# A change to a kernel

A Trainium2 kernel in raw Bass. Each change is traced through the code before it is run; then its result is given, and at the end why.

## The inputs

From the reference program:

~~~python
kernel_name = 'mk_decoder_preln_d1_seqx_r4_0e5453'
~~~

The reference program's inputs, by name, type and shape:

~~~text
x: float32 [8, 512, 256]
ctx_1024: float32 [8, 512, 256]
L0_attn_W_A: float32 [16, 256]
L0_attn_W_V: float32 [256, 256]
L0_attn_W_O: float32 [256, 256]
L0_attn_b_O: float32 [256]
L0_xattn_WK: float32 [256, 256]
L0_xattn_WV: float32 [256, 256]
L0_xattn_WQ: float32 [256, 256]
L0_ffn_router_w: float32 [256, 16]
L0_ffn_wg_r: float32 [16, 256, 64]
L0_ffn_wu_r: float32 [16, 256, 64]
L0_ffn_wd_r: float32 [16, 64, 256]
L0_ffn_wg_s: float32 [2, 256, 128]
L0_ffn_wu_s: float32 [2, 256, 128]
L0_ffn_wd_s: float32 [2, 128, 256]
~~~

## The kernel

This version passes the check below. Parts that the changes do not touch are left out, as marked.

~~~python
from contextlib import ExitStack
import concourse.bass as bass
from concourse import mybir
P = 128
ALU = mybir.AluOpType
ACT = mybir.ActivationFunctionType
AX = mybir.AxisListType
F32 = mybir.dt.float32
F16 = mybir.dt.float16
BF16 = mybir.dt.bfloat16
U32 = mybir.dt.uint32
I32 = mybir.dt.int32
B, S, E = 8, 512, 256
H, D = 16, 16
NE, MR = 16, 64
C = S // P
K2 = E // P
NSH = 2
PAIRS = NE * MR // P
MID = NSH + PAIRS
# ... lines 21 to 24 left out
SLOTS = 3
X_H = 256.0
X_W = 64.0
# ... lines 28 to 30 left out
X_QK = 1024.0
X_Q = 256.0
X_VX = 16.0
# ... lines 34 to 42 stand in the diff
    def at(self, n, count):
        return n * self.per_round + (count + self.before)
# ... lines 45 to 50 left out
        self.ready, self.taken = Signal(ready, n, n), Signal(taken, n, n)
    def bank(self, use):
        return self.banks[self.order.index(use) % 2]
    def is_ready(self, it, use):
        return self.ready.at(it, self.order.index(use) + 1)
    def was_ready(self, it, use):
        return self.ready.at(it, self.order.index(use) + 1 - len(self.order))
    def is_taken(self, it, use):
        return self.taken.at(it, self.order.index(use) + 1)
    def is_free(self, it, use):
        return self.taken.at(it, self.order.index(use) - 1)
    def reach(self, eng, signal, it, use=None):
        key = (id(eng), signal is self.ready)
        at = self.reached.get(key, 0)
# ... lines 65 to 72 left out
    def take(self, dve, it, use):
        self.reach(dve, self.taken, it, use)
# ... lines 75 to 77 left out
def three_passes(pe, out, stationary, moving, start, stop, **kw):
    pe.matmul(out, stationary[0], moving[0], start=start, stop=False, **kw)
    pe.matmul(out, stationary[0], moving[1], start=False, stop=False, **kw)
    return pe.matmul(out, stationary[1], moving[0], start=False, stop=stop, **kw)
def decoder_layer(nc, x, ctxT, wa, wv, wo, bo, wq, wk, wvx, rw, gu_s, wd_s, gu_r, wd_r, out):
    with ExitStack() as ctx:
        def sb(name, shape, dt=F32):
            return ctx.enter_context(nc.sbuf_tensor(name, shape, dt))
        def bank(name, shape=(P, 512), dt=F32):
            return ctx.enter_context(nc.psum_tensor(name, list(shape), dt))
        def sem(name):
            return ctx.enter_context(nc.semaphore(name))
        def sig(name, per_batch, before=0):
            return Signal(sem(name), per_batch, before)
# ... lines 92 to 99 stand in the diff
        w_gu = sb("w_gu", [P, 2, K2, 2 * MID * P], F16)
        w_d = sb("w_d", [P, 2, MID, E], F16)
# ... lines 102 to 109 left out
        b_o = sb("b_o", [P, E])
# ... lines 111 to 123 left out
        cT_in = sb("cT_in", [P, K2, S])
        cT = sb("cT", [P, 2, K2, S], F16)
        mix = sb("mix", [P, C, E])
        mixT = sb("mixT", [P, 2, K2, S], F16)
        vx = sb("vx", [P, 2, C, E], F16)
        qT = sb("qT", [P, 2, K2, S], F16)
        x_res = sb("x_res", [P, C, E])
        h2 = sb("h2", [P, C, E])
        h2T = sb("h2T", [P, 2, K2, S], F16)
# ... lines 133 to 138 left out
        probT = sb("probT", [P, 2, 2, S], F16)
        h3 = sb("h3", [P, C, E])
        x_out = sb("x_out", [P, C, E])
        h3T = sb("h3T", [P, 2, K2, S], F16)
        logit = sb("logit", [P, C, NE])
# ... lines 144 to 160 left out
        mid = sb("mid", [P, 2, SLOTS, S], F16)
# ... lines 162 to 165 left out
        loads = [
            ("wa", wa, w_a, K2, H),
            ("wv", wv, w_v, K2, E),
            ("wq", wq, w_q, K2, E),
            ("wk", wk, w_k, K2, E),
            ("wvx", wvx, w_vx, K2, E),
# ... lines 172 to 179 left out
        EARLY, MIDDLE = names.index("wk") + 1, names.index("rw")
        borrowed = {"gu_s": (x_out, 0), "wd_s": (h3, 0), "wo": (h3, 2), "wvx": (x_res, 0)}
        stage = sb("stage", [P, sum(k * n for name, _, _, k, n in loads if name not in borrowed)])
        staged, at = {}, 0
        for name, _, _, k, n in loads:
# ... lines 185 to 187 left out
            else:
                flat = stage[:, at:at + k * n]
# ... lines 190 to 200 stand in the diff
        w_lo = sem("w_lo")
        qk_product = sem("qk_product")
        qk_hi = sem("qk_hi")
        qk_lo = sem("qk_lo")
        const_made = sem("const_made")
        pads_stored = sem("pads_stored")
# ... lines 207 to 213 stand in the diff
        stats_done = [sig(f"stats_done{n}", 1) for n in range(3)]
        aggr_done = [sig(f"aggr_done{n}", 1) for n in range(3)]
        eps_added = [sig(f"eps_added{n}", 1) for n in range(3)]
        rstd_done = [sig(f"rstd_done{n}", 1) for n in range(3)]
# ... lines 218 to 224 stand in the diff
        mixT_hi = sig("mixT_hi", 2)
        z_maxed = sig("z_maxed", 2)
        z_exped = sig("z_exped", 1)
# ... lines 228 to 239 stand in the diff
        prob_scaled = sig("prob_scaled", C)
# ... lines 241 to 256 left out
        y_taken = sig("y_taken", 1, 2)
        def hold(eng, signal, value):
            eng.wait_ge(signal.sem, value)
            eng.sem_inc(held[eng.engine], 1)
        def backwards(row):
            return row.rearrange("p (c t) -> p c t", t=P)[:, :, ::-1]
        def parts(t, *index):
            return [t[(slice(None), a, *index)] for a in range(2)]
        def iterations(eng, iteration, start=1):
# ... lines 266 to 269 left out
            with eng.Fori(2, B - 1) as it:
                iteration(it, True, True, True, True)
# ... lines 272 to 277 stand in the diff
            def load_x(b):
# ... lines 279 to 298 stand in the diff
                    sp.dma_start(z_dram[it, :, PAD:ZROW].rearrange("(a h) s -> h a s", a=2),
                                 z_parts[:]).then_inc(z_stored.sem, 16)
                if d:
                    sp.wait_ge(turned.taken.sem, turned.is_taken(it, "combT"))
                    sp.dma_start(comb_dram, combT[:]).then_inc(comb_stored.sem, 16)
                    sp.wait_ge(comb_stored.sem, comb_stored.at(it - 2, 16))
                    for at in range(0, PAIRS, PAIRS // 2):
                        for g in range(2):
                            rows_of = bass.AP(comb_dram.tensor, comb_dram.offset + (2 * at + g) * S,
# ... lines 308 to 313 stand in the diff
                        sp.wait_ge(pads_stored, 16)
                    if m:
                        sp.wait_ge(mix_ready.sem, mix_ready.at(it - 1, 2))
                    for a in range(2):
# ... lines 318 to 327 stand in the diff
            iteration(0, True, False, False, True)
            iteration(1, True, True, False, True)
            sp.wait_ge(w_lo, len(loads))
# ... lines 331 to 333 left out
        def _(pool):
# ... lines 335 to 344 left out
            pool.tensor_copy(expert_no[:], expert_no_i[:]).then_inc(const_made, 1)
# ... lines 346 to 352 stand in the diff
                hold(pool, aggr_done[n], aggr_done[n].at(b, 1))
                pool.tensor_scalar(var_eps[n][:], mean_var[n][:, :, 1], EPS, X_H ** -2, ALU.add,
                                   ALU.mult).then_inc(eps_added[n].sem, 1)
                pool.wait_ge(eps_added[n].sem, eps_added[n].at(b, 1))
                pool.tensor_tensor(rstd[n][:], var_eps[n][:], minus_half[:], ALU.pow).then_inc(rstd_done[n].sem, 1)
            def part_mid(b, j):
                pool.wait_ge(mid_hi.sem, mid_hi.at(b, j + 1))
                pool.tensor_tensor(mid[:, 1, j % SLOTS], gated[:, j % SLOTS], mid[:, 0, j % SLOTS],
                                   ALU.subtract).then_inc(mid_split.sem, 1)
            def add_bias(b):
                pool.wait_ge(bo_loaded, 16)
# ... lines 364 to 375 stand in the diff
                    hold(pool, score.taken, score.is_taken(it, "z"))
                    pool.tensor_scalar(z_norm[:], z_exp[:], z_rsum[:], X_Z, ALU.mult, ALU.mult)\
# ... lines 378 to 388 left out
                if f and m:
                    pool.wait_ge(rows.taken.sem, rows.is_taken(it, "o2"))
                    add_bias(it)
# ... lines 392 to 402 stand in the diff
        @block.scalar
        def _(act):
            act.sem_inc(mix_taken.sem, 2)
            act.sem_inc(y_stored.sem, 16)
            def part_weights(some):
                for n in some:
                    name, _, dst, _, _ = loads[n]
# ... lines 410 to 416 left out
            def part_turned(it, b, dst, hi, use, scale=1.0, reverse=False):
                for k in range(K2):
                    act.wait_ge(turned.ready.sem, turned.is_ready(it, f"{use}.{k}"))
                    src = turned.bank(f"{use}.{k}")[:]
                    act.activation(dst[:, 0, k], backwards(src) if reverse else src, ACT.Copy,
                                   scale=scale).then_inc(hi.sem, 1)
            def take_mix(b, g):
                act.wait_ge(mix_ready.sem, mix_ready.at(b, g + 1))
                act.activation(mix[:, :, P * g:P * g + P].rearrange("p c (h d) -> p h c d", d=D),
                               wide[:, g].rearrange("p (h c d) -> p h c d", c=C, d=D),
                               ACT.Copy, scale=X_MIX / (X_Z * X_V)).then_inc(mix_taken.sem, 1)
            def part_values(it, b, c):
# ... lines 429 to 443 stand in the diff
                act.activation(prob[:, c % 2, 0:n], score.bank(f"s{c}")[:, 0:n], ACT.Exp, bias=s_bias[:, c:c + 1],
                               scale=1 / (X_Q * X_H), accum_out=s_sum[:, c:c + 1]).then_inc(prob_ready.sem, 1)
            def part_prob(it, b, c):
                act.wait_ge(turned.ready.sem, turned.is_ready(it, f"pt{c}"))
                n = P * (c + 1)
                act.activation(probT[:, 0, c % 2, 0:n], turned.bank(f"pt{c}")[:, 0:n], ACT.Copy,
                               scale=X_P).then_inc(probT_hi.sem, 1)
            def tanh(it, b, j):
                act.wait_ge(mid_split.sem, mid_split.at(b, j + 1 - SLOTS))
                act.wait_ge(score.ready.sem, score.is_ready(it, f"g{j}"))
                act.activation(gated[:, j % SLOTS], score.bank(f"g{j}")[:], ACT.Tanh,
                               scale=0.5 / (X_H * X_W)).then_inc(tanh_done.sem, 1)
            def part_mid(b, j):
# ... lines 457 to 466 stand in the diff
                    act.wait_ge(shifted.sem, shifted.at(it - 2, 2))
                    act.activation(e2[:], e2_in[:], ACT.Exp).then_inc(l_exped.sem, 1)
                    act.activation(l_exp[:], l_shift[:], ACT.Exp).then_inc(l_exped.sem, 1)
                if m:
# ... lines 471 to 506 stand in the diff
                    part_mid(it - 2, MID - 1)
                if n:
                    part_turned(it, it + 1, h1T, h1T_hi, "h1", reverse=True)
            part_weights(range(EARLY))
# ... lines 511 to 516 stand in the diff
        @block.vector
        def _(dve):
            turned.begin(dve, turned.taken, "h1.0")
            for banks in (score, rows):
# ... lines 521 to 527 stand in the diff
                    name, _, dst, _, _ = loads[n]
                    dve.wait_ge(w_hi, n + 1)
                    dve.scalar_tensor_tensor(dst[:, 1], staged[name], X_W, dst[:, 0], ALU.mult,
                                             ALU.subtract).then_inc(w_lo, 1)
# ... lines 532 to 536 left out
            def statistics(n, src, blocks):
                for c in blocks:
                    last = dve.bn_stats(stats[n][:, c], src[:, c])
                return last
# ... lines 541 to 554 left out
            def part_turned(it, b, dst, hi, use, reverse=False):
                for k in range(K2):
                    turned.take(dve, it, f"{use}.{k}")
                    dve.wait_ge(hi.sem, hi.at(b, k + 1))
                    src = turned.bank(f"{use}.{k}")[:]
                    dve.tensor_tensor(dst[:, 1, k], backwards(src) if reverse else src, dst[:, 0, k],
                                      ALU.subtract).then_inc(turned.taken.sem, 1)
            def part_values(it, b, c):
                rows.take(dve, it, f"v{c}")
                dve.wait_ge(val_hi.sem, val_hi.at(b, c // 2 + 1))
# ... lines 565 to 576 stand in the diff
                dve.reduce_max(s_nmax[:, c:c + 1], score.bank(f"s{c}")[:, 0:P * (c + 1)], AX.X,
# ... lines 578 to 581 left out
            def score_sum(it, b, c):
                dve.wait_ge(prob_ready.sem, prob_ready.at(b, c + 1))
                dve.tensor_scalar(s_scaled[:, c:c + 1], s_sum[:, c:c + 1], X_P * X_VX, None,
                                  ALU.mult).then_inc(prob_scaled.sem, 1)
                dve.wait_ge(prob_scaled.sem, prob_scaled.at(b, c + 1))
                dve.reciprocal(s_rsum[:, c:c + 1], s_scaled[:, c:c + 1]).then_inc(score.taken.sem, 1)
            def part_prob(it, b, c):
                turned.take(dve, it, f"pt{c}")
                dve.wait_ge(probT_hi.sem, probT_hi.at(b, c + 1))
                n = P * (c + 1)
                dve.scalar_tensor_tensor(probT[:, 1, c % 2, 0:n], turned.bank(f"pt{c}")[:, 0:n], X_P,
                                         probT[:, 0, c % 2, 0:n], ALU.mult, ALU.subtract).then_inc(turned.taken.sem, 1)
            def attended(it, c):
                rows.take(dve, it, f"p{c}")
                dve.wait_ge(score.taken.sem, score.is_taken(it, f"s{c}"))
                dve.wait_ge(rows.ready.sem, rows.is_ready(it, f"p{c}"))
                dve.scalar_tensor_tensor(x_res[:, c], rows.bank(f"p{c}")[:, 0:E], s_rsum[:, c:c + 1], x_res[:, c],
                                         ALU.mult, ALU.add).then_inc(rows.taken.sem, 1)
# ... lines 600 to 619 left out
                dve.wait_ge(rows.ready.sem, rows.is_ready(it, "logit"))
                dve.tensor_scalar(logit[:], rows.bank("logit")[:, 0:C * NE].rearrange("p (c e) -> p c e", c=C),
                                  1 / (X_H * X_W), None, ALU.mult).then_inc(rows.taken.sem, 1)
# ... lines 623 to 654 left out
            def take_comb(it):
                turned.take(dve, it, "combT")
                dve.wait_ge(turned.ready.sem, turned.is_ready(it, "combT"))
                dve.tensor_copy(combT[:], turned.bank("combT")[0:NE, :]).then_inc(turned.taken.sem, 1)
            def x_statistics(b):
# ... lines 660 to 665 stand in the diff
                    dve.reduce_max(z_nmax[:], score.bank("z")[0:H, :], AX.X, negate=True).then_inc(z_maxed.sem, 1)
                    dve.wait_ge(z_maxed.sem, z_maxed.at(it, 1))
                    dve.tensor_scalar(z_bias[:], z_nmax[:], D ** -0.5 / (X_H * X_W), None,
                                      ALU.mult).then_inc(z_maxed.sem, 1)
                if d:
                    route(it, it - 2)
                    if not m:
                        score.take(dve, it, "g0")
                        rows.take(dve, it, "u0")
# ... lines 675 to 680 stand in the diff
                    part_values(it, it, 0)
                if m:
# ... lines 683 to 690 stand in the diff
                        rows.take(dve, it, f"o{c}")
                        dve.wait_ge(rows.ready.sem, rows.is_ready(it, f"o{c}"))
                        dve.scalar_tensor_tensor(x_res[:, c:c + 2],
                                                 rows.bank(f"o{c}")[:].rearrange("p (c e) -> p c e", c=2),
                                                 1 / (X_MIX * X_W), x_bo[:, c:c + 2], ALU.mult,
                                                 ALU.add).then_inc(rows.taken.sem, 1)
# ... lines 697 to 747 stand in the diff
                if n:
# ... lines 749 to 771 left out
        def _(pe):
# ... lines 773 to 779 stand in the diff
                    turned.fill(pe, it, f"{use}.{k}")
# ... lines 781 to 784 left out
            def project(it, use, src, w):
                rows.fill(pe, it, use)
                for c in range(2):
                    at = P * (int(use[-1]) + c)
                    for k in range(K2):
# ... lines 790 to 795 stand in the diff
                    pe.wait_ge(rows.taken.sem, rows.is_taken(it - 1, "v2"))
                    pe.wait_ge(y_taken.sem, y_taken.at(b, -1))
# ... lines 798 to 814 left out
            def turn_probs(it, b, c):
                turned.fill(pe, it, f"pt{c}")
                pe.wait_ge(prob_ready.sem, prob_ready.at(b, c + 1))
                for t in range(c + 1):
                    last = pe.transpose(turned.bank(f"pt{c}")[:, P * t:P * t + P], prob[:, c % 2, P * t:P * t + P],
                                        ident[:])
                last.then_inc(turned.ready.sem, 1)
            def attend(it, c):
                rows.fill(pe, it, f"p{c}")
                pe.wait_ge(turned.taken.sem, turned.is_taken(it, f"pt{c}"))
                for t in range(c + 1):
                    last = three_passes(pe, rows.bank(f"p{c}")[:, 0:E], parts(probT, c % 2, slice(P * t, P * t + P)),
                                        parts(vx, t, slice(None)), start=(t == 0), stop=(t == c))
                last.then_inc(rows.ready.sem, 1)
# ... lines 829 to 836 left out
            def turn_comb(it):
                turned.fill(pe, it, "combT")
                pe.wait_ge(weighed.sem, weighed.at(it - 2, 8))
                for c in range(C):
                    last = pe.transpose(turned.bank("combT")[0:NE, P * c:P * c + P], comb[:, c], ident[:])
                last.then_inc(turned.ready.sem, 1)
            def down(b, j):
                pe.wait_ge(mid_split.sem, mid_split.at(b, j + 1))
                for c in range(C):
                    last = three_passes(pe, wide[:, c // 2, E * (c % 2):E * (c % 2) + E],
                                        parts(mid, j % SLOTS, slice(P * c, P * c + P)), parts(w_d, j, slice(None)),
                                        start=(j == 0 and c % 2 == 0), stop=(j == MID - 1), skip_group_check=True)
# ... lines 849 to 854 stand in the diff
# ... lines 855 to 860 left out
                if f:
                    score.fill(pe, it, "z")
                    pe.wait_ge(turned.taken.sem, turned.is_taken(it - 1, "h1.1"))
                    for k in range(K2):
# ... lines 865 to 871 stand in the diff
                    project(it, "v0", h1T, w_v)
                if m:
                    pe.wait_ge(mix_taken.sem, mix_taken.at(it - 1, 2))
# ... lines 875 to 927 stand in the diff
# ... lines 928 to 930 left out
                if n:
                    pe.wait_ge(h_ready[0].sem, h_ready[0].at(it + 1, 1))
# ... lines 933 to 938 stand in the diff
            turn(-1, "h1", h1)
            turned.reach(pe, turned.ready, -1)
            pe.wait_ge(w_lo, EARLY)
            for n in range(K2):
                for k in range(K2):
# ... lines 944 to 952 stand in the diff
# ... lines 953 to 989 left out
~~~

## The check

Each version is built for the chip and then run in the instruction-level simulator with its race detector on. The run must end, and the outputs must be finite and agree with the reference within bounds. A version can fail by a data race, a semaphore race, a deadlock, NaN or inf, wrong values, a read of memory that it has not written, or a refusal by the build. The simulator fills memory that was never written with NaN and refuses most reads of bytes that still belong to an earlier tile.

## Change 1, to the kernel above

~~~diff
--- before.py
+++ after.py
@@ -34,9 +34,13 @@
 X_P = 4096.0
 X_MID = 16.0
 TURNED = ["mix.0", "mix.1", "combT", "h2.0", "h2.1", "pt0", "pt1", "pt2", "pt3", "h3.0", "h3.1", "h1.0", "h1.1", "none"]
-SCORE = ["z", "g0", "g1", "s0", "s1", "g2", "s2", "g3", "s3", "g4", "g5", "g6", "g7", "g8", "g9", "none"]
-ROWS = (["logit", "v0", "v2", "x0", "o0", "o2", "x2", "u0", "u1", "u2", "u3", "p0", "u4", "p1", "u5", "p2"]
-        + ["u6", "p3", "u7", "u8", "u9", "none"])
+SCORE = ["z", "g0", "g1", "g2", "s0", "s1", "g3", "s2", "g4", "s3", "g5", "g6", "g7", "g8", "g9", "none"]
+ROWS = (["logit", "v0", "v2", "u0", "o0", "o2", "u1", "u2", "u3", "u4", "p0", "u5", "p1", "u6", "p2", "u7"]
+        + ["p3", "u8", "u9", "none"])
+AHEAD = 3
+CONTEXT_AT = {3: ((4, (0, 1)),), 4: ((4, (2, 3)),), 5: ((5, (0, 1)),), 6: ((5, (2, 3)),),
+              7: ((6, (0, 1, 2, 3)),), 8: ((7, (0, 1, 2, 3)),)}
+UNITS = 4
 class Signal:
     def __init__(self, sem, per_round, before=0):
         self.sem, self.per_round, self.before = sem, per_round, before
@@ -92,8 +96,8 @@
         w_a = sb("w_a", [P, 2, K2, H], F16)
         w_v = sb("w_v", [P, 2, K2, E], F16)
         w_o = sb("w_o", [P, 2, K2, E], F16)
-        w_q = sb("w_q", [P, 2, K2, E], F16)
-        w_k = sb("w_k", [P, 2, K2, E], F16)
+        w_q_k = sb("w_q_k", [P, 2, 2, K2, E], F16)
+        w_q, w_k = w_q_k[:, 0], w_q_k[:, 1]
         w_qk = sb("w_qk", [P, 2, K2, E], F16)
         w_vx = sb("w_vx", [P, 2, K2, E], F16)
         w_r = sb("w_r", [P, 2, K2, NE], F16)
@@ -190,11 +194,23 @@
                 at += k * n
             staged[name] = flat.rearrange("p (k n) -> p k n", k=k)
         comb_rows = stage[:, 0:PAIRS * S].rearrange("p (q s) -> p q s", q=PAIRS)
+        cT_ins = [cT_in[:], mid[:].rearrange("p a j s -> p (a j s)").bitcast(F32)[:, 0:K2 * S]
+                  .rearrange("p (k s) -> p k s", k=K2)]
+        cTs = [cT[:], w_q_k[:].rearrange("p w a k e -> p (w a k e)").rearrange("p (a k s) -> p a k s", a=2, k=K2)]
+        pairs = [(qT[:], vx[:]), (mixT[:], probT[:].rearrange("p a n (k e) -> p a (n k) e", e=E)),
+                 (h2T[:], h3T[:].rearrange("p a k (n e) -> p a (k n) e", e=E))]
+        for n in range(3):
+            q_v = [stage[:, 1024 * (2 * n + i):1024 * (2 * n + i + 1)].bitcast(F16) for i in range(2)]
+            pairs.append((q_v[0].rearrange("p (a k s) -> p a k s", a=2, k=K2),
+                          q_v[1].rearrange("p (a c e) -> p a c e", a=2, c=C)))
+        pairs += [pairs[3], pairs[4]]
         turned = Banks(TURNED, [bank(f"turned{k}") for k in range(2)], sem("turned_ready"), sem("turned_taken"))
         score = Banks(SCORE, [bank(f"score{k}") for k in range(2)], sem("score_ready"), sem("score_taken"))
         rows = Banks(ROWS, [bank(f"rows{k}") for k in range(2)], sem("rows_ready"), sem("rows_taken"))
         wide = bank("wide", [P, 2, 512])
         comb_dram = nc.dram_tensor("comb_scratch", [NE, S], F32, kind="Internal").ap()
+        q_dram = nc.dram_tensor("q_scratch", [B, P, 2 * K2 * S], F16, kind="Internal").ap()
+        v_dram = nc.dram_tensor("v_scratch", [B, P, 2 * C * E], F16, kind="Internal").ap()
         z_dram = nc.dram_tensor("z_scratch", [B, 2 * H, ZROW], F16, kind="Internal").ap()
         w_loaded = [sem(f"loaded_{n}") for n, *_ in loads]
         w_hi = sem("w_hi")
@@ -207,7 +223,9 @@
         bo_loaded = sem("bo_loaded")
         held = {eng.engine: sem(f"held_{n}") for n, eng in (("dve", nc.vector), ("pool", nc.gpsimd))}
         x_loaded = sig("x_loaded", 16)
-        c_loaded = sig("c_loaded", 16)
+        c_loaded = [sem(f"c_loaded{n}") for n in range(2)]
+        ctx_stored = [sem(f"ctx_stored{n}") for n in range(B)]
+        ctx_loaded = sig("ctx_loaded", 32)
         z_stored = sig("z_stored", 16)
         toep_loaded = sig("toep_loaded", 32)
         y_stored = sig("y_stored", 16, 16)
@@ -218,7 +236,10 @@
         h_ready = [sig(f"h_ready{n}", 1, 1) for n in range(3)]
         x_biased = sig("x_biased", 1, 1)
         c_hi = sig("c_hi", K2)
-        c_split = sig("c_split", K2, K2)
+        c_split = sig("c_split", K2)
+        ctx_ready = sig("ctx_ready", UNITS)
+        ctx_hi = sig("ctx_hi", UNITS)
+        ctx_taken = sig("ctx_taken", UNITS)
         h1T_hi = sig("h1T_hi", 2)
         h2T_hi = sig("h2T_hi", 2)
         h3T_hi = sig("h3T_hi", 2)
@@ -228,12 +249,8 @@
         z_scaled = sig("z_scaled", 2)
         z_split = sig("z_split", 1)
         val_hi = sig("val_hi", C // 2)
-        vx_hi = sig("vx_hi", C // 2)
         mix_ready = sig("mix_ready", 2)
         mix_taken = sig("mix_taken", 2, 2)
-        q_ready = sig("q_ready", 2, 2)
-        q_hi = sig("q_hi", 2)
-        q_split = sig("q_split", 2, 2)
         row_max = sig("row_max", C)
         score_maxed = sig("score_maxed", C)
         prob_ready = sig("prob_ready", C)
@@ -272,6 +289,10 @@
             iteration(B - 1, True, True, True, False)
             iteration(B, False, True, True, False)
             iteration(B + 1, False, False, True, False)
+        def context_unit(n, u, half):
+            if u < K2:
+                return pairs[n][0][:, half, u], X_Q / X_QK
+            return (pairs[n][1][:, half, 2 * (u - K2):2 * (u - K2) + 2].rearrange("p c e -> p (c e)"), X_VX / X_W)
         block = ctx.enter_context(nc.Block())
         @block.sync
         def _(sp):
@@ -279,20 +300,31 @@
                 sp.wait_ge(h_ready[0].sem, h_ready[0].at(b, 0))
                 sp.wait_ge(x_biased.sem, x_biased.at(b, 0))
                 sp.dma_start(x_in[:], x[b].rearrange("(c p) e -> p c e", p=P)).then_inc(x_loaded.sem, 16)
-            def load_context(b):
-                sp.wait_ge(c_split.sem, c_split.at(b, 0))
-                sp.dma_start(cT_in[:], ctxT[b].rearrange("(k p) s -> p k s", p=P)).then_inc(c_loaded.sem, 16)
+            def load_context(n):
+                if n >= 2:
+                    sp.wait_ge(c_split.sem, c_split.at(n - 2, K2))
+                sp.dma_start(cT_ins[n % 2], ctxT[n].rearrange("(k p) s -> p k s", p=P)).then_inc(c_loaded[n % 2], 16)
+            def store_context(n):
+                sp.wait_ge(ctx_taken.sem, ctx_taken.at(n, UNITS))
+                for dram, buf, inner in ((q_dram, pairs[n][0], "p a k s -> p (a k s)"),
+                                         (v_dram, pairs[n][1], "p a c e -> p (a c e)")):
+                    sp.dma_start(dram[n], buf.rearrange(inner)).then_inc(ctx_stored[n], 16)
+            def fetch_context(it, b):
+                sp.wait_ge(rows.ready.sem, rows.is_ready(it, "p3"))
+                sp.dma_start(qT[:].rearrange("p a k s -> p (a k s)"), q_dram[b]).then_inc(ctx_loaded.sem, 16)
+                sp.dma_start(vx[:].rearrange("p a c e -> p (a c e)"), v_dram[b]).then_inc(ctx_loaded.sem, 16)
             load_x(0)
             for n, (name, src, _, _, _) in enumerate(loads):
-                if n == MIDDLE:
+                sp.dma_start(staged[name], src.rearrange("(k p) n -> p k n", p=P)).then_inc(w_loaded[n], 16)
+                if name == "wk":
+                    load_context(0)
+                    sp.dma_start(b_o[:], bo.partition_broadcast(P)).then_inc(bo_loaded, 16)
+                if name == "wo":
                     sp.wait_ge(const_made, 1)
                     sp.dma_start(z_dram.rearrange("b r s -> (b r) s")[:, 0:PAD].rearrange("(n p) s -> p n s", p=P),
                                  zeros16[:]).then_inc(pads_stored, 16)
-                    load_x(1)
-                sp.dma_start(staged[name], src.rearrange("(k p) n -> p k n", p=P)).then_inc(w_loaded[n], 16)
-                if name == "wk":
-                    sp.dma_start(b_o[:], bo.partition_broadcast(P)).then_inc(bo_loaded, 16)
-                    load_context(0)
+            load_context(1)
+            load_x(1)
             def iteration(it, f, m, d, n):
                 if f:
                     sp.wait_ge(z_split.sem, z_split.at(it, 1))
@@ -308,6 +340,8 @@
                                               [[0, MR], [2 * S, PAIRS // 2], [1, S]])
                             sp.dma_start(comb_rows[MR * g:MR * g + MR, at:at + PAIRS // 2], rows_of)\
                                 .then_inc(comb_loaded[2 * at // PAIRS].sem, 16)
+                if f and m and not d:
+                    store_context(2)
                 if f:
                     sp.wait_ge(z_stored.sem, z_stored.at(it, 16))
                     if not m:
@@ -318,10 +352,21 @@
                         src = z_dram[it, a * H:(a + 1) * H, PAD - P + 1:ZROW]
                         skewed = bass.AP(src.tensor, src.offset, [[1, P], [ZROW, H], [1, S]])
                         sp.dma_start(toep[:, a], skewed).then_inc(toep_loaded.sem, 16)
-                if n:
-                    if m:
-                        load_x(it + 1)
-                    load_context(it + 1)
+                if f and not m:
+                    load_context(2)
+                    load_context(3)
+                    store_context(1)
+                if n and m:
+                    load_x(it + 1)
+                if f and m and not d:
+                    for k in range(4, B):
+                        load_context(k)
+                        store_context(k - 1)
+                    store_context(B - 1)
+                    for k in range(1, B):
+                        sp.wait_ge(ctx_stored[k], 32)
+                if f and m:
+                    fetch_context(it, it)
                 if d:
                     sp.wait_ge(y_taken.sem, y_taken.at(it - 2, 1))
                     sp.dma_start(out[it - 2].rearrange("(c p) e -> p c e", p=P), x_out[:]).then_inc(y_stored.sem, 16)
@@ -346,7 +391,6 @@
             pool.wait_ge(const_made, 8)
             pool.tensor_copy(ident16[:], ident[:]).then_inc(const_made, 1)
             pool.sem_inc(x_biased.sem, 1)
-            pool.sem_inc(c_split.sem, K2)
             pool.sem_inc(x_kept.sem, 1)
             pool.sem_inc(mid_split.sem, MID)
             def reciprocal_deviation(b, n):
@@ -364,12 +408,17 @@
                 for c in range(C):
                     last = pool.tensor_tensor(x_bo[:, c], x_in[:, c], b_o[:], ALU.add)
                 last.then_inc(x_biased.sem, 1)
-            def part_context_columns(b, k):
-                pool.wait_ge(c_hi.sem, c_hi.at(b, k + 1))
-                pool.tensor_tensor(cT[:, 1, k], cT_in[:, k], cT[:, 0, k], ALU.subtract).then_inc(c_split.sem, 1)
+            def part_context_columns(n):
+                for k in range(K2):
+                    pool.wait_ge(c_hi.sem, c_hi.at(n, k + 1))
+                    pool.tensor_tensor(cTs[n % 2][:, 1, k], cT_ins[n % 2][:, k], cTs[n % 2][:, 0, k],
+                                       ALU.subtract).then_inc(c_split.sem, 1)
             def iteration(it, f, m, d, n):
+                first = f and m and not d
                 if f and not m:
                     add_bias(it)
+                if first:
+                    part_context_columns(2)
                 if f:
                     if m:
                         pool.wait_ge(z_stored.sem, z_stored.at(it, 0))
@@ -392,11 +441,13 @@
                 for j in range(MID):
                     if d:
                         part_mid(it - 2, j)
-                    if f and j in (2, 3):
-                        part_context_columns(it, j - 2)
-                    if n and j == (4 if d else 1):
+                    if f and not m and j in (0, 2):
+                        part_context_columns(j // 2)
+                    if first and j in (0, 2, 4, 7, 9):
+                        part_context_columns({0: 3, 2: 4, 4: 5, 7: 6, 9: 7}[j])
+                    if n and j == (4 if d else 5 if m else 1):
                         reciprocal_deviation(it + 1, 0)
-                    if m and j == 5:
+                    if m and j == (8 if first else 5):
                         reciprocal_deviation(it - 1, 2)
             reciprocal_deviation(0, 0)
             iterations(pool, iteration, 0)
@@ -429,15 +480,19 @@
                 act.wait_ge(rows.ready.sem, rows.is_ready(it, f"v{c}"))
                 act.activation(val[:, 0, c:c + 2].rearrange("p c e -> p (c e)"), rows.bank(f"v{c}")[:], ACT.Copy,
                                scale=X_V / (X_H * X_W)).then_inc(val_hi.sem, 1)
-            def part_context(it, b, c):
-                act.wait_ge(rows.ready.sem, rows.is_ready(it, f"x{c}"))
-                act.activation(vx[:, 0, c:c + 2].rearrange("p c e -> p (c e)"), rows.bank(f"x{c}")[:], ACT.Copy,
-                               scale=X_VX / X_W).then_inc(vx_hi.sem, 1)
-            def part_context_columns(b):
-                act.wait_ge(c_loaded.sem, c_loaded.at(b, 16))
-                act.wait_ge(q_ready.sem, q_ready.at(b, 0))
+            def part_context_columns(n):
+                act.wait_ge(c_loaded[n % 2], 16 * (n // 2 + 1))
+                if n >= 2:
+                    act.wait_ge(ctx_ready.sem, ctx_ready.at(n - 2, UNITS))
                 for k in range(K2):
-                    act.activation(cT[:, 0, k], cT_in[:, k], ACT.Copy).then_inc(c_hi.sem, 1)
+                    act.activation(cTs[n % 2][:, 0, k], cT_ins[n % 2][:, k], ACT.Copy).then_inc(c_hi.sem, 1)
+            def part_context(n, units):
+                if n >= 6 and 0 in units:
+                    act.wait_ge(ctx_stored[n - 3], 32)
+                for u in units:
+                    act.wait_ge(ctx_ready.sem, ctx_ready.at(n, u + 1))
+                    dst, scale = context_unit(n, u, 0)
+                    act.activation(dst, wide[:, u % 2], ACT.Copy, scale=scale).then_inc(ctx_hi.sem, 1)
             def exp_scores(it, b, c):
                 act.wait_ge(score_maxed.sem, score_maxed.at(b, c + 1))
                 n = P * (c + 1)
@@ -457,10 +512,17 @@
                 act.wait_ge(gated_done.sem, gated_done.at(b, j + 1))
                 act.activation(mid[:, 0, j % SLOTS], gated[:, j % SLOTS], ACT.Copy).then_inc(mid_hi.sem, 1)
             def iteration(it, f, m, d, n):
+                first = f and m and not d
+                if first:
+                    part_context_columns(2)
+                    part_context(1, range(UNITS))
                 if f:
                     act.wait_ge(z_maxed.sem, z_maxed.at(it, 2))
                     act.activation(z_exp[:], backwards(score.bank("z")[0:H, :]), ACT.Exp, bias=z_bias[:],
                                    scale=D ** -0.5 / (X_H * X_W), accum_out=z_sum[:]).then_inc(z_exped.sem, 1)
+                if first:
+                    part_context_columns(3)
+                    part_context(2, range(UNITS))
                 if m:
                     take_mix(it - 1, 0)
                 if d:
@@ -471,36 +533,43 @@
                     take_mix(it - 1, 1)
                 if f:
                     part_values(it, it, 0)
+                if first:
+                    act.wait_ge(ctx_stored[1], 32)
                 if m:
                     part_turned(it, it - 1, mixT, mixT_hi, "mix")
                 if f:
                     part_values(it, it, 2)
-                if m:
-                    part_context(it, it - 1, 0)
-                    part_context(it, it - 1, 2)
-                    for k in range(K2):
-                        act.wait_ge(q_ready.sem, q_ready.at(it - 1, k + 1))
-                        act.activation(qT[:, 0, k], wide[:, k], ACT.Copy, scale=X_Q / X_QK).then_inc(q_hi.sem, 1)
-                if d:
-                    tanh(it, it - 2, 0)
+                if f and not m:
+                    part_context_columns(1)
+                    part_context(0, range(UNITS))
+                for j in range(AHEAD):
+                    if d:
+                        tanh(it, it - 2, j)
+                        if j:
+                            part_mid(it - 2, j - 1)
+                if first:
+                    act.wait_ge(w_lo, len(loads))
+                    part_context_columns(4)
+                    part_context(3, range(UNITS))
+                    part_context_columns(5)
+                    act.wait_ge(ctx_stored[2], 32)
                 if m:
                     part_turned(it, it - 1, h2T, h2T_hi, "h2")
-                if d:
-                    tanh(it, it - 2, 1)
-                    part_mid(it - 2, 0)
-                if m:
                     exp_scores(it, it - 1, 0)
                     exp_scores(it, it - 1, 1)
-                for j in range(2, MID):
+                for j in range(AHEAD, MID):
                     if d:
                         tanh(it, it - 2, j)
                         part_mid(it - 2, j - 1)
-                    if m and j < C + 2:
-                        part_prob(it, it - 1, j - 2)
-                        if j < C:
-                            exp_scores(it, it - 1, j)
-                    if f and j == 3:
-                        part_context_columns(it)
+                    if m and j < C + AHEAD:
+                        part_prob(it, it - 1, j - AHEAD)
+                        if j - 1 < C:
+                            exp_scores(it, it - 1, j - 1)
+                    if first and j in CONTEXT_AT:
+                        for k, units in CONTEXT_AT[j]:
+                            part_context(k, units)
+                            if units[-1] == UNITS - 1 and k + 2 < B:
+                                part_context_columns(k + 2)
                 if m:
                     part_turned(it, it - 1, h3T, h3T_hi, "h3")
                 if d:
@@ -511,6 +580,7 @@
             part_turned(-1, 0, h1T, h1T_hi, "h1", reverse=True)
             part_product()
             part_weights(range(EARLY, MIDDLE))
+            part_context_columns(0)
             iteration(0, True, False, False, True)
             part_weights(range(MIDDLE, len(loads)))
             iterations(act, iteration)
@@ -521,7 +591,6 @@
                 dve.sem_inc(banks.taken.sem, len(banks.order))
             for n in range(3):
                 dve.sem_inc(h_ready[n].sem, 1)
-            dve.sem_inc(q_split.sem, 2)
             dve.sem_inc(y_taken.sem, 2)
             def part_weights(some):
                 for n in some:
@@ -565,12 +634,13 @@
                 dve.scalar_tensor_tensor(val[:, 1, c:c + 2].rearrange("p c e -> p (c e)"), rows.bank(f"v{c}")[:],
                                          X_V / (X_H * X_W), val[:, 0, c:c + 2].rearrange("p c e -> p (c e)"),
                                          ALU.mult, ALU.subtract).then_inc(rows.taken.sem, 1)
-            def part_context(it, b, c):
-                rows.take(dve, it, f"x{c}")
-                dve.wait_ge(vx_hi.sem, vx_hi.at(b, c // 2 + 1))
-                dve.scalar_tensor_tensor(vx[:, 1, c:c + 2].rearrange("p c e -> p (c e)"), rows.bank(f"x{c}")[:],
-                                         X_VX / X_W, vx[:, 0, c:c + 2].rearrange("p c e -> p (c e)"),
-                                         ALU.mult, ALU.subtract).then_inc(rows.taken.sem, 1)
+            def part_context(n, units):
+                for u in units:
+                    dve.wait_ge(ctx_hi.sem, ctx_hi.at(n, u + 1))
+                    hi, scale = context_unit(n, u, 0)
+                    lo, _ = context_unit(n, u, 1)
+                    dve.scalar_tensor_tensor(lo, wide[:, u % 2], scale, hi, ALU.mult,
+                                             ALU.subtract).then_inc(ctx_taken.sem, 1)
             def score_max(it, b, c):
                 score.take(dve, it, f"s{c}")
                 dve.wait_ge(score.ready.sem, score.is_ready(it, f"s{c}"))
@@ -660,6 +730,9 @@
                 dve.wait_ge(x_loaded.sem, x_loaded.at(b, 16))
                 aggregate(b, 0, statistics(0, x_in, range(C)))
             def iteration(it, f, m, d, n):
+                first = f and m and not d
+                if first:
+                    part_context(1, range(UNITS))
                 if f:
                     score.take(dve, it, "z")
                     dve.wait_ge(score.ready.sem, score.is_ready(it, "z"))
@@ -675,6 +748,8 @@
                 if f:
                     dve.wait_ge(z_exped.sem, z_exped.at(it, 1))
                     dve.reciprocal(z_rsum[:], z_sum[:]).then_inc(score.taken.sem, 1)
+                if first:
+                    part_context(2, range(UNITS))
                 if d:
                     weigh(it - 2)
                 if f:
@@ -683,8 +758,13 @@
                     part_turned(it, it - 1, mixT, mixT_hi, "mix")
                 if f:
                     part_values(it, it, 2)
-                if m:
-                    part_context(it, it - 1, 0)
+                if f and not m:
+                    part_context(0, range(UNITS))
+                if d and m:
+                    take_comb(it)
+                if d:
+                    gate(it, it - 2, 0)
+                if m:
                     dve.wait_ge(x_biased.sem, x_biased.at(it - 1, 1))
                     dve.wait_ge(x_kept.sem, x_kept.at(it - 2, 1))
                     for c in range(0, C, 2):
@@ -697,51 +777,52 @@
                         hold(dve, rows.taken, rows.is_taken(it, f"o{c}"))
                         last = statistics(1, x_res, range(c, c + 2))
                     aggregate(it - 1, 1, last)
-                    part_context(it, it - 1, 2)
-                    if d:
-                        take_comb(it)
-                    for k in range(K2):
-                        dve.wait_ge(q_hi.sem, q_hi.at(it - 1, k + 1))
-                        dve.scalar_tensor_tensor(qT[:, 1, k], wide[:, k], X_Q / X_QK, qT[:, 0, k], ALU.mult,
-                                                 ALU.subtract).then_inc(q_split.sem, 1)
+                if d and not m:
+                    take_comb(it)
+                if d:
+                    gate(it, it - 2, 1)
+                if first:
+                    part_context(3, (0, 1))
+                if m:
                     normalise(it - 1, it, 1, x_res, h2)
-                if d:
-                    gate(it, it - 2, 0)
-                    if not m:
-                        take_comb(it)
+                if first:
+                    part_context(3, (2, 3))
+                if d:
+                    gate(it, it - 2, 2)
                 if m:
                     part_turned(it, it - 1, h2T, h2T_hi, "h2")
-                if d:
-                    gate(it, it - 2, 1)
-                if m:
                     for c in range(2):
                         score_max(it, it - 1, c)
                         score_sum(it, it - 1, c)
-                for j in range(2, MID):
+                for j in range(AHEAD, MID):
                     if d:
                         gate(it, it - 2, j)
                     if m:
-                        if not d and j - 2 < C:
-                            part_prob(it, it - 1, j - 2)
-                        if 0 <= j - 3 < C:
-                            attended(it, j - 3)
-                        if 0 <= j - 4 < C - 1:
-                            hold(dve, rows.taken, rows.is_taken(it, f"p{j - 4}"))
-                            statistics(2, x_res, [j - 4])
-                        if d and j - 2 < C:
-                            part_prob(it, it - 1, j - 2)
-                        if j < C:
-                            score_max(it, it - 1, j)
-                            score_sum(it, it - 1, j)
-                        if j == 6:
+                        at = j - AHEAD
+                        if not d and at < C:
+                            part_prob(it, it - 1, at)
+                        if 0 <= at - 1 < C:
+                            attended(it, at - 1)
+                        if 0 <= at - 2 < C - 1:
+                            hold(dve, rows.taken, rows.is_taken(it, f"p{at - 2}"))
+                            statistics(2, x_res, [at - 2])
+                        if d and at < C:
+                            part_prob(it, it - 1, at)
+                        if j - 1 < C:
+                            score_max(it, it - 1, j - 1)
+                            score_sum(it, it - 1, j - 1)
+                        if at == C:
                             hold(dve, rows.taken, rows.is_taken(it, "p3"))
                             aggregate(it - 1, 2, statistics(2, x_res, [C - 1]))
-                        if j == 7:
+                        if at == C + 1:
                             normalise(it - 1, it, 2, x_res, h3)
+                    if first and j in CONTEXT_AT:
+                        for k, units in CONTEXT_AT[j]:
+                            part_context(k, units)
                     if n:
                         if j == 5:
                             x_statistics(it + 1)
-                        if j == 8:
+                        if j == MID - 1:
                             normalise(it + 1, it, 0, x_in, h1)
                 if m:
                     part_turned(it, it - 1, h3T, h3T_hi, "h3")
@@ -773,7 +854,6 @@
             turned.begin(pe, turned.ready, "h1.0")
             for banks in (score, rows):
                 pe.sem_inc(banks.ready.sem, len(banks.order))
-            pe.sem_inc(q_ready.sem, 2)
             pe.wait_ge(const_made, 9)
             def turn(it, use, src):
                 for k in range(K2):
@@ -790,6 +870,26 @@
                         last = three_passes(pe, rows.bank(use)[:, E * c:E * c + E], parts(src, k, slice(at, at + P)),
                                             parts(w, k, slice(None)), start=(k == 0), stop=(k == K2 - 1))
                 last.then_inc(rows.ready.sem, 1)
+            def context(n, units):
+                if 0 in units:
+                    pe.wait_ge(c_split.sem, c_split.at(n, K2))
+                for u in units:
+                    if ctx_taken.at(n, u - 1) > 0:
+                        pe.wait_ge(ctx_taken.sem, ctx_taken.at(n, u - 1))
+                    for c in range(2):
+                        for k in range(K2):
+                            if u < K2:
+                                if c:
+                                    continue
+                                last = three_passes(pe, wide[:, u], parts(w_qk, k, slice(P * u, P * u + P)),
+                                                    parts(cTs[n % 2], k, slice(None)), start=(k == 0),
+                                                    stop=(k == K2 - 1))
+                            else:
+                                at = P * (2 * (u - K2) + c)
+                                last = three_passes(pe, wide[:, u % 2, E * c:E * c + E],
+                                                    parts(cTs[n % 2], k, slice(at, at + P)),
+                                                    parts(w_vx, k, slice(None)), start=(k == 0), stop=(k == K2 - 1))
+                    last.then_inc(ctx_ready.sem, 1)
             def toeplitz(it, b, g):
                 if g == 0:
                     pe.wait_ge(toep_loaded.sem, toep_loaded.at(b, 32))
@@ -849,6 +949,7 @@
                 if j == MID - 1:
                     last.then_inc(y_ready.sem, 1)
             def iteration(it, f, m, d, n):
+                first = f and m and not d
                 if d:
                     rows.fill(pe, it, "logit")
                     pe.wait_ge(turned.taken.sem, turned.is_taken(it - 1, "h3.1"))
@@ -865,7 +966,10 @@
                         last = three_passes(pe, score.bank("z")[0:H, :], parts(w_a, k, slice(None)),
                                             parts(h1T, k, slice(None)), start=(k == 0), stop=(k == K2 - 1))
                     last.then_inc(score.ready.sem, 1)
-                if m:
+                if first:
+                    context(2, range(UNITS))
+                if m:
+                    pe.wait_ge(ctx_taken.sem, ctx_taken.at(2 if first else B - 1, UNITS))
                     toeplitz(it, it - 1, 0)
                     toeplitz(it, it - 1, 1)
                 if f:
@@ -875,53 +979,60 @@
                     turn(it, "mix", mix)
                 if f:
                     project(it, "v2", h1T, w_v)
-                if m:
-                    pe.wait_ge(c_split.sem, c_split.at(it - 1, K2))
-                    project(it, "x0", cT, w_vx)
+                if f and not m:
+                    context(0, range(UNITS))
+                if d and m:
+                    turn_comb(it)
+                if d:
+                    gate_up(it, 0)
+                if m:
                     pe.wait_ge(turned.taken.sem, turned.is_taken(it, "mix.1"))
                     project(it, "o0", mixT, w_o)
                     project(it, "o2", mixT, w_o)
-                    project(it, "x2", cT, w_vx)
-                    if d:
-                        turn_comb(it)
-                    for h in range(K2):
-                        for k in range(K2):
-                            last = three_passes(pe, wide[:, h], parts(w_qk, k, slice(P * h, P * h + P)),
-                                                parts(cT, k, slice(None)), start=(k == 0), stop=(k == K2 - 1))
-                        last.then_inc(q_ready.sem, 1)
-                if d:
-                    gate_up(it, 0)
-                    if not m:
-                        turn_comb(it)
+                if d and not m:
+                    turn_comb(it)
+                if d:
+                    gate_up(it, 1)
+                if d and m:
+                    down(it - 2, 0)
+                if d:
+                    gate_up(it, 2)
+                if d and not m:
+                    pe.wait_ge(y_taken.sem, y_taken.at(it - 2, 0))
+                    down(it - 2, 0)
+                if first:
+                    context(3, range(UNITS))
                 if m:
                     pe.wait_ge(h_ready[1].sem, h_ready[1].at(it - 1, 1))
                     turn(it, "h2", h2)
-                if d:
-                    gate_up(it, 1)
-                if m:
-                    pe.wait_ge(q_split.sem, q_split.at(it - 1, 2))
+                if d and m:
+                    down(it - 2, 1)
+                if m:
+                    pe.wait_ge(ctx_loaded.sem, ctx_loaded.at(it - 1, 0))
+                    if first:
+                        pe.wait_ge(ctx_taken.sem, ctx_taken.at(0, UNITS))
                     pe.wait_ge(turned.taken.sem, turned.is_taken(it, "h2.1"))
                     scores(it, 0)
                     scores(it, 1)
-                if d and m:
-                    down(it - 2, 0)
-                for j in range(2, MID):
+                for j in range(AHEAD, MID):
                     if d:
                         gate_up(it, j)
                     if m:
-                        if d and 0 <= j - 3 < C:
-                            attend(it, j - 3)
-                        if j - 2 < C:
-                            turn_probs(it, it - 1, j - 2)
-                        if j < C:
-                            scores(it, j)
-                        if not d and 0 <= j - 3 < C:
-                            attend(it, j - 3)
-                    if d and m and j < C:
+                        at = j - AHEAD
+                        if d and 0 <= at - 1 < C:
+                            attend(it, at - 1)
+                        if at < C:
+                            turn_probs(it, it - 1, at)
+                        if j - 1 < C:
+                            scores(it, j - 1)
+                        if not d and 0 <= at - 1 < C:
+                            attend(it, at - 1)
+                    if first and j in CONTEXT_AT:
+                        for k, units in CONTEXT_AT[j]:
+                            context(k, units)
+                    if d and m and j <= C:
                         down(it - 2, j - 1)
-                    if d and not m and j == 2:
-                        pe.wait_ge(y_taken.sem, y_taken.at(it - 2, 0))
-                    if d and (not m or j > C):
+                    if d and (not m or j > C + 1):
                         down(it - 2, j - 2)
                 if m:
                     pe.wait_ge(h_ready[2].sem, h_ready[2].at(it - 1, 1))
@@ -933,6 +1044,8 @@
                     turn(it, "h1", h1)
                 if d:
                     down(it - 2, MID - 1)
+                if f and not m:
+                    context(1, range(UNITS))
                 for banks in (turned, score, rows):
                     banks.reach(pe, banks.ready, it)
             pe.wait_ge(h_ready[0].sem, h_ready[0].at(0, 1))
@@ -944,9 +1057,9 @@
                     last = three_passes(pe, wide[:, n, 0:E], parts(w_q, k, slice(P * n, P * n + P)),
                                         parts(w_k, k, slice(None)), start=(k == 0), stop=(k == K2 - 1))
                 last.then_inc(qk_product, 1)
+            pe.wait_ge(w_lo, MIDDLE)
+            pe.wait_ge(qk_lo, 2)
             iteration(0, True, False, False, True)
-            pe.wait_ge(qk_lo, 2)
-            pe.wait_ge(w_lo, MIDDLE)
             iteration(1, True, True, False, True)
             pe.wait_ge(w_lo, len(loads))
             with pe.Fori(2, B - 1) as it:
~~~

### Trace

1. Hunks in order.
 - SCORE and ROWS are reordered. x0 and x2 go, and AHEAD, CONTEXT_AT and UNITS arrive.
 - `w_q` and `w_k` become halves of `w_q_k`.
 - New views: `cT_ins`, `cTs` and `pairs`, over cT_in, mid, cT, w_q_k, qT, vx, mixT, probT, h2T, h3T and stage. DRAM `q_scratch` and `v_scratch` are new.
 - Semaphores: `c_loaded` pair, `ctx_stored[8]`, ctx_loaded, ctx_ready, ctx_hi, ctx_taken; vx_hi and q_* go.
 - SP: load_context(n), store_context, fetch_context.
 - Pool, ACT, DVE and PE: context work moves into iterations 0 and 1. The gate/up run leads by three, and `down` moves.

2. View sizes. mid is 2·3·512 = 3072 fp16 = 1536 fp32, and 1024 are used. w_q_k is 2·2·2·256 = 2048 fp16, equal to a·k·s = 2·2·512. The stage holds wa 32, wv, wq and wk 512 each, rw 32, gu_r 4096, wd_r 2048 (taking the shapes of w_gu and w_d), about 7744 fp32; the three stage pairs use 6144. probT and h3T regroup to [P,2,4,256] contiguously. No large buffer is added. All fit.

3. Bank order against issue order.
 - PE with f, m, d: logit, v0, v2, u0, o0, o2, u1, u2, then j=3: u3; j=4: u4, p0; j=5: u5, p1; j=6: u6, p2; j=7: u7, p3; u8, u9. This is ROWS exactly (20 entries, even).
 - Scores: z, g0, g1, g2, s0, s1, g3, s2, g4, s3, g5 to g9. This is SCORE (16, even).
 - turn_comb still follows mix and precedes h2 in TURNED.

4. Is `mid` overwritten before `down` reads it? ACT `part_mid` waits only on gated_done, so slot j%3 needs down(j-3) ahead of gate_up(j) on PE. With d and m: down 0 and 1 precede the loop, 2 at j=3, 3 at j=4, none at j=5, 4 to 7 at j=6..9. gate_up(6) needs down(3) at j=4; gate_up(7) needs down(4) at j=6; gate_up(9) needs down(6) at j=8. Without m: down 0 first, then j-2. The Trainium skill's TensorE page says matmuls complete in program order, so this holds. down(8) must be in left-out lines: the old loop also ended at 7.

5. Does the new lead deadlock?
 - PE runs gate_up(0), o0, o2, gate_up(1), down(0). down(0) needs Pool `part_mid(0)`, whose add_bias waits for o2 taken. DVE runs gate(0), then the o reads, so that arrives. ACT runs tanh(0), tanh(1), part_mid(0), tanh(2), part_mid(1), so it supplies mid 0 before tanh(2).
 - Pool with d stops at j=5 for aggr_done[2], now made at DVE j=7. DVE first needs gate(6) and gate(7). tanh(7) waits for mid_split j=4, and PE down(5) needs part_mid(5); both precede Pool's stop. No cycle.

6. Skipped uses without m: u1's fill needs o0's skipped turn counted. DVE does this on reaching u1 in gate(1). Gate's body is left out, so whether its `take` comes before the tanh wait is unseen. The old SCORE had the same two-skip gap before g2 (s0, s1), which supports an early score take. The rows take stays unseen.

7. Context 0 and 1.
 - SP loads 0 after wk, and 1 after all weights. ACT columns(0) precede iteration 0; columns(1) write w_q_k after part_product, whose result came from PE reads of w_q and w_k. PE waits `qk_lo` 2 and `w_lo` MIDDLE before iteration 0, so w_qk and w_vx are written and wide is free.
 - Pool handles column sets at j=0 and j=2; the j=1 wait is for x_statistics(1) at DVE j=5. DVE reaches it after part_context(0), which needs only c_split(0). load_x(1) needs add_bias(0), ahead of Pool's loop. PE context(1) comes after the h1 turn. It closes.

8. wide within a context. Unit u waits ctx_taken 4n+u-1: for n=2, u=0 that is 7, which includes unit 2 of context 1, the last user of bank 0; u=2 waits 9, unit 0 of its own context. ACT reads a bank, increments ctx_hi, then DVE reads it; ACT's next unit is in the other bank. PE starts two groups in one bank only one after the other, so `first_mm` clears bits of a finished group, and the PSUM page says data stay. Toeplitz at iteration 1 waits 12, at iteration 2 waits 32; context(3) follows mix_taken.

9. Iteration 1 cycle check.
 - context(2) needs c_split 6; Pool does columns(2) first; ACT does them after c_loaded[0] ≥ 32, issued by SP in iteration 0 before store_context(1) blocks.
 - store_context(1) needs ctx_taken 8, from DVE's first block. store_context(2) needs 12, from the block after z_rsum.
 - load_context(4) follows load_x(2), which needs add_bias(1), after o2. ACT columns(4) then proceed; part_context(3); columns(5) need load 5 after store 3, count 16, which DVE reaches after normalise 1, whose rstd request comes from a left-out Pool line.
 - j=4: columns(6) need load 6 after store 4, given by DVE's (4,(2,3)) at j=4. j=6: columns(7) need store 5, likewise.
 - Pool: columns 4 at j=2, 5 at j=4, x deviation at j=5 (DVE j=5), 6 at j=7, deviation 2 at j=8 (DVE j=7), 7 at j=9. PE contexts 6 at j=7 and 7 at j=8 can be served. No loop forms.

10. Borrowed destinations. mixT/probT: ACT waits ctx_stored[1] 32 before the mix turn. h2T/h3T: ctx_stored[2] 32 before h2. DVE writes lo halves after ACT's hi. Stage: ACT waits w_lo len(loads), so all staged weights are consumed. pairs[6] and pairs[7] reuse 3 and 4 after ctx_stored[3] and [4]. comb_rows overwrites stage at iteration 2 only after SP waited all ctx_stored 1..7. mid at iteration 2: ACT writes it after part_context(7), which follows c_split(7), the last Pool read of the odd input.

11. Fetch. SP waits p3 ready of iteration `it`, so PE has finished qT and vx. PE waits ctx_loaded 32·(it-1): 0 at 1, 32 at 2, 224 at 8, where seven fetches gave 224. Both DMAs are required at the full count, and the next fetch needs p3 of that same iteration, so no early increment can fill the count. c_loaded has one semaphore per slot. q_dram[0] is neither stored nor fetched.

12. Forecast. The riskiest new access is the fetch over qT and vx, closed by `sp.wait_ge(rows.ready.sem, rows.is_ready(it, "p3"))`. The residual doubts are gate's left-out rows take and the hidden Pool order. The printed lines show every borrowed buffer ordered and every wait reachable, so the expected result is a pass.

Verdict before the run: it passes the check (chance of passing: 80 in 100).

### Result

The version passed the check.

## Why change 1 passed

A near version deadlocked:

~~~text
DeadlockException: Deadlock detected!
simulate(): machine quiescent with 19 timeline(s) still parked — deadlock:
  core 0 I-120: parked on SemWait { wait: SyncWait { sync_type: semaphore, id: 162, ant_name: Some("ctx_taken"), wait_mode: sem_ge_imm, wait_value: Some(32), wait_reg: None }, receive_overhead_ns: 0 }
  core 0 I-1505: parked on SemWait { wait: SyncWait { sync_type: semaphore, id: 161, ant_name: Some("ctx_hi"), wait_mode: sem_ge_imm, wait_value: Some(29), wait_reg: None }, receive_overhead_ns: 7 }
[cut]
~~~

From that version to this one:

~~~diff
--- before.py
+++ after.py
@@ -550,6 +550,7 @@
                 if first:
                     act.wait_ge(w_lo, len(loads))
+                    part_context_columns(4)
                     part_context(3, range(UNITS))
-                    part_context_columns(4)
+                    part_context_columns(5)
                     act.wait_ge(ctx_stored[2], 32)
                 if m:
~~~

The tightest place is the context pipeline in iteration 1. `c_hi` is a running count, so ACT must split the columns of every context exactly once, in order. Here ACT splits 2 and 3, then 4 and 5, and the loop adds `k + 2` for k = 4 and 5, giving 6 and 7. The line that completes the set is `part_context_columns(5)`. It must follow `part_context(3, range(UNITS))`, since it waits for `ctx_ready` 16 and PE needs context 3's early units evacuated first.

The near version called `part_context_columns(4)` after `part_context(3, ...)` and never called 5. ACT therefore gave 7 × 2 = 14 `c_hi` increments. Pool's waits for context 5 (11, 12) were met by the columns of 6, and those for context 6 (13, 14) by the columns of 7. Pool then waits for 15, PE's `context(7, ...)` for `c_split` 16, and ACT for `ctx_ready` 29. That matches the message: `ctx_hi` 29 is DVE's first wait for context 7, and `ctx_taken` 32 is likely SP's `store_context` for context 7. The message names neither engine. The deciding rule, that a counted wait needs as many increments as it counts, comes from the code and the message.

The trace in hindsight. The forecast was right. Step 9 decided it: it places columns 4 and 5 around `part_context(3)`, follows 6 and 7 through the loop, and matches each to its load and Pool slot. It does not total `c_hi`, which is 16 for eight contexts. Step 4 (`down(8)`), step 6 (the `take` in gate) and step 9 (the rstd request for normalise 1) rested on left-out lines. The pass shows that none of these deadlocked or raced in the simulator. It shows nothing about a chip run.

To carry over. When a pipeline over a running semaphore count is unrolled by hand, list every index each engine handles and compare totals: a skipped producer call, if the later ones still run, lets later increments meet earlier waits, and the hang can then show only at the last index.
